# A change to a kernel

A Trainium2 kernel in Tile for eight cores. Each change is traced through the code before it is run; then its result is given, and at the end why.

## The inputs

From the reference program:

~~~python
kernel_name = 'mk_sandwich_d1_jaxref_r8_0aab4e'
~~~

The reference program's inputs, by name, type and shape, before any split over the cores:

~~~text
L0_attn_input_states: bfloat16 [4, 512, 512]
L0_attn_in_proj_w: bfloat16 [18560, 512]
L0_attn_conv_w: bfloat16 [10240, 1, 4]
L0_attn_conv_b: bfloat16 [10240]
L0_attn_dt_bias: bfloat16 [128]
L0_attn_A_log: bfloat16 [128]
L0_attn_D: bfloat16 [128]
L0_attn_norm_w: bfloat16 [8192]
L0_attn_out_w: bfloat16 [512, 8192]
L0_ffn_gate_w: bfloat16 [8, 512]
L0_ffn_base_w: bfloat16 [512, 512]
L0_ffn_base_b: bfloat16 [512]
L0_ffn_lora_A: bfloat16 [8, 16, 512]
L0_ffn_lora_B: bfloat16 [8, 512, 16]
~~~

## The kernel

This version passes the check below.

~~~python
import itertools
import math
import concourse.bass as bass
from concourse import mybir
from concourse.kernels.custom_comms import mesh
F = mybir.dt.float32
B = mybir.dt.bfloat16
ACT = mybir.ActivationFunctionType
OP = mybir.AluOpType
AX = mybir.AxisListType
PSUM = bass.MemoryType.PSUM
DRAM = bass.MemoryType.DRAM
GROUPS = [list(range(8))]
ALL = ("core_a", "core_b", "hbm")
EPS = 1e-5
LOG_FLOOR = 2.0 ** -63
STEP_FLOOR = -104.0
SIG_SHIFT = 29.0 * math.log(2.0)
SIG_SCALE = 2.0 ** 29
def input_shard_spec():
    return {
        "L0_attn_dt_bias": (ALL,),
        "L0_attn_A_log": (ALL,),
        "L0_attn_D": (ALL,),
        "L0_attn_norm_w": (ALL,),
        "L0_attn_out_w": (None, ALL),
    }
def kernel(tc, ins, outs):
    nc = tc.nc
    V, S, PE, PL, SY = nc.vector, nc.scalar, nc.tensor, nc.gpsimd, nc.sync
    x_in = ins["L0_attn_input_states"][:, :, :]
    w_in = ins["L0_attn_in_proj_w"][:, :]
    cw_in = ins["L0_attn_conv_w"][:, :, :].rearrange("c o k -> c (o k)")
    cb_in = ins["L0_attn_conv_b"]
    ow_in = ins["L0_attn_out_w"][:, :]
    out = outs[0]
    from contextlib import ExitStack
    ctx = ExitStack()
    with ctx:
        ctx.enter_context(tc.manual_schedule())
        cst = ctx.enter_context(tc.tile_pool(name="cst", bufs=1))
        wk = ctx.enter_context(tc.tile_pool(name="wk", bufs=2))
        sm = ctx.enter_context(tc.tile_pool(name="sm", bufs=2))
        pq = ctx.enter_context(tc.tile_pool(name="pq", bufs=2, space=PSUM))
        pj = ctx.enter_context(tc.tile_pool(name="pj", bufs=4, space=PSUM))
        drp = ctx.enter_context(tc.tile_pool(name="drp", bufs=1, space=DRAM))
        pid = nc.sync.partition_id()
        def mm(o, l, r, start, stop):
            PE.matmul(o, lhsT=l, rhs=r, start=start, stop=stop)
        def psb(shape):
            return pj.tile(shape, B, tag="pj", name="pjb")
        def psf(shape):
            return pj.tile(shape, F, tag="pj", name="pjf")
        def psb(shape, name="pjb"):
            return pj.tile(shape, B, tag="pj", name=name)
        def psf(shape, name="pjf"):
            return pj.tile(shape, F, tag="pj", name=name)
        def psd(name="dbl"):
            return pq.tile([128, 2, 512], F, tag="dbl", name=name)
        def staging(shape, name):
            return wk.tile(shape, B, tag="E", name=name, bufs=6)
        def small(shape, name):
            return wk.tile(shape, B, tag="wx", name=name, bufs=5)
        xo = small([128, 2, 512], "xo")
        for a in range(2):
            SY.dma_start(out=xo[:, a, :], in_=x_in[2 * a:2 * a + 2, bass.ds(pid * 64, 64), :])
        dtw = small([32, 512], "dtw")
        V.memset(dtw[:], 0.0)
        SY.dma_start(out=dtw[0:16, :], in_=w_in[bass.ds(18432 + pid * 16, 16), :])
        def load4(row0):
            t = staging([128, 4, 512], "w4")
            SY.dma_start(out=t[:], in_=w_in[bass.ds(row0, 512), :].rearrange("(a p) d -> p a d", p=128))
            return t
        w4 = [load4(8192 + pid * 1024)]
        wbc = small([128, 2, 512], "wbc")
        SY.dma_start(out=wbc[:, 0, :], in_=w_in[bass.ds(16384 + pid * 128, 128), :])
        SY.dma_start(out=wbc[:, 1, :], in_=w_in[bass.ds(17408 + pid * 128, 128), :])
        cwn = cst.tile([128, 8, 4], B, name="cwn")
        cwbc = cst.tile([128, 2, 4], B, name="cwbc")
        cbx = cst.tile([128, 10], B, name="cbx")
        hp16 = cst.tile([16, 2], B, name="hp16")
        with nc.allow_non_contiguous_dma(reason="per-channel parameters"):
            SY.dma_start(out=hp16[:, 0:1], in_=ins["L0_attn_dt_bias"][:].rearrange("(p o) -> p o", o=1))
            SY.dma_start(out=hp16[:, 1:2], in_=ins["L0_attn_A_log"][:].rearrange("(p o) -> p o", o=1))
            SY.dma_start(out=cwn[:], in_=cw_in[bass.ds(pid * 1024, 1024), :].rearrange("(m p) k -> p m k", p=128))
            SY.dma_start(out=cwbc[:, 0, :], in_=cw_in[bass.ds(8192 + pid * 128, 128), :])
            SY.dma_start(out=cwbc[0:96, 1, :], in_=cw_in[bass.ds(9216 + pid * 128 + 32, 96), :])
            SY.dma_start(out=cwbc[96:128, 1, :], in_=cw_in[bass.ds(9216 + pid * 128, 32), :])
            SY.dma_start(out=cbx[:, 0:8], in_=cb_in[bass.ds(pid * 1024, 1024)].rearrange("(m p) -> p m", p=128))
            SY.dma_start(out=cbx[:, 8:9], in_=cb_in[bass.ds(8192 + pid * 128, 128)].rearrange("(m p) -> p m", p=128))
            SY.dma_start(out=cbx[:, 9:10], in_=cb_in[bass.ds(9216 + pid * 128, 128)].rearrange("(m p) -> p m", p=128))
        ident = cst.tile([128, 128], B, name="ident")
        PL.memset(ident[:], 1.0)
        PL.affine_select(out=ident[:], in_=ident[:], compare_op=OP.is_equal, fill=0.0, base=0, pattern=[[-1, 128]], channel_multiplier=1)
        maskT = cst.tile([128, 128], B, name="maskT")
        PL.memset(maskT[:], SIG_SCALE)
        PL.affine_select(out=maskT[:], in_=maskT[:], compare_op=OP.is_ge, fill=0.0, base=0, pattern=[[1, 128]], channel_multiplier=-1)
        mreset = wk.tile([128, 512], B, name="mreset", tag="si", bufs=4)
        PL.memset(mreset[:], 1.0)
        PL.memset(mreset[:].rearrange("p (c t) -> p c t", c=4)[:, :, 0:1], 0.0)
        sigb = cst.tile([128, 1], F, name="sigb")
        V.memset(sigb[:], -SIG_SHIFT)
        ones_c = cst.tile([128, 1], B, name="ones_c")
        V.memset(ones_c[:], 1.0)
        ones_r = cst.tile([1, 128], B, name="ones_r")
        V.memset(ones_r[:], 1.0)
        xbp = [cst.tile([128, 2, 516], B, name="xbp%d" % q) for q in range(5)]
        for t in xbp:
            V.memset(t[:, :, 0:4], 0.0)
        nhalf = cst.tile([128, 1], F, name="nhalf")
        V.memset(nhalf[:], -0.5)
        def rsqrt(dst, src):
            PL.tensor_tensor(dst, src, nhalf[0:src.shape[0], :], op=OP.pow)
        def ln_stats(src, rows):
            st = sm.tile([128, 6], F, name="lnst")
            V.bn_stats(st[0:rows], src)
            mv = sm.tile([128, 2], F, name="lnmv")
            V.bn_aggr(mv[0:rows], st[0:rows])
            rs = sm.tile([128, 1], F, name="lnrs")
            ve = sm.tile([128, 1], F, name="lnve")
            V.tensor_scalar(ve[0:rows], mv[0:rows, 1:2], EPS, None, op0=OP.add)
            rsqrt(rs[0:rows], ve[0:rows])
            return mv, rs
        id32 = cst.tile([128, 32], B, name="id32")
        with nc.allow_low_precision(reason="sums of zeros and a one"):
            V.tensor_reduce(out=id32[:], in_=ident[:].rearrange("p (g q) -> p q g", g=4), axis=AX.X, op=OP.add)
        ind = cst.tile([128, 4], F, name="ind")
        V.tensor_reduce(out=ind[:], in_=ident[:].rearrange("p (g q) -> p g q", g=4)[:, :, 3:15].rearrange("p g (h s) -> p h g s", s=3), axis=AX.XY, op=OP.add)
        V.tensor_scalar(ind[:], ind[:], -1.0, None, op0=OP.mult)
        rep = cst.tile([16, 4, 32], B, name="rep")
        V.tensor_copy(rep[:], ident[0:16, None, 0:32].to_broadcast([16, 4, 32]))
        SE = cst.tile([128, 4, 512], B, name="SE")
        MEs = [cst.tile([128, 4, 512], B, name="ME%d" % q) for q in range(2)]
        ev0 = cst.tile([128, 8, 4, 64], B, name="ev0")
        ev1 = cst.tile([128, 8, 4, 192], B, name="ev1")
        def evk(b, k, lo=0, hi=8):
            return ev0[:, lo:hi, k, :] if b == 0 else ev1[:, lo:hi, k, (b - 1) * 64:b * 64]
        own0 = small([128, 4, 64], "own0")
        own1 = small([128, 4, 192], "own1")
        tp0 = [psb([128, 4, 128]) for _ in range(2)]
        with tc.collective(replica_groups=GROUPS, shared_outs=[ev0[:], ev1[:]], sems=2) as cc:
            lns = [ln_stats(xo[:, a, :], 128) for a in range(2)]
            for a in range(2):
                mv, rs = lns[a]
                xn = sm.tile([128, 512], B, name="xn")
                V.tensor_scalar(xn[:], xo[:, a, :], mv[:, 0:1], rs[:, 0:1], op0=OP.subtract, op1=OP.mult)
                for k in range(4):
                    PE.transpose(tp0[a][:, k, :], xn[:, k * 128:(k + 1) * 128], ident[:])
                if a == 0:
                    V.tensor_copy(own0[:], tp0[0][:, :, 0:64])
                    cc.remote_dma_broadcast_einops(ev0[:], own0[:], remote_sem=cc.sems[0], repeat="R p k t -> S p R k t")
                    V.tensor_copy(own1[:, :, 0:64], tp0[0][:, :, 64:128])
            V.tensor_copy(own1[:, :, 64:192], tp0[1][:])
            cc.remote_dma_broadcast_einops(ev1[:], own1[:], remote_sem=cc.sems[1], repeat="R p k t -> S p R k t")
            cc.wait_inc(cc.sems[0], 16, acquire=[ev0[:]])
            cc.wait_inc(cc.sems[1], 16, acquire=[ev1[:]])
        PL.memset(SE[:], 1.0)
        for q in range(2):
            PL.tensor_copy(MEs[q][:], ind[:, :, None].to_broadcast([128, 4, 512]))
        WT = cst.tile([128, 4, 2304], B, name="WT")
        dtT = cst.tile([128, 4, 32], B, name="dtT")
        tpd = psb([128, 4, 32])
        for k in range(4):
            PE.transpose(tpd[:, k, :], dtw[0:32, k * 128:(k + 1) * 128], ident[0:32, 0:32])
        V.tensor_copy(dtT[:], tpd[:])
        php = psf([128, 2])
        mm(php[:], rep[:].rearrange("p b q -> p (b q)"), hp16[:], True, True)
        dtb = cst.tile([128, 1], F, name="dtb")
        V.tensor_copy(dtb[:], php[:, 0:1])
        Aneg = cst.tile([128, 1], F, name="Aneg")
        S.activation(Aneg[:], php[:, 1:2], ACT.Exp)
        V.tensor_scalar(Aneg[:], Aneg[:], -1.0, None, op0=OP.mult)
        def prep_x(wt, g2, a0, both=False):
            tp = psb([128, 2, 4, 128])
            for a in range(2):
                for k in range(4):
                    PE.transpose(tp[:, a, k, :], wt[:, a0 + a, k * 128:(k + 1) * 128], ident[:])
            dst = WT[:, :, g2 * 512:(g2 + 1) * 512].rearrange("p k (j i c) -> p k j i c", j=4, i=4)
            for a in range(2):
                (S.copy if a and both else V.tensor_copy)(dst[:, :, :, a0 + a, :], tp[:, a].rearrange("p k (j c) -> p k j c", j=4))
        def prep_o(wt, m, a0, on_act):
            tp = psb([128, 4, 256])
            for a in range(2):
                for k in range(4):
                    PE.transpose(tp[:, k, a * 128:(a + 1) * 128], wt[:, a0 + a, k * 128:(k + 1) * 128], ident[:])
            (S.copy if on_act else V.tensor_copy)(WT[:, :, m * 128:(m + 2) * 128], tp[:])
        warm = cst.tile([128, 1], F, name="warm")
        S.activation(warm[:], sigb[:], ACT.Softplus)
        tpb = psb([128, 4, 256])
        for a in range(2):
            for k in range(4):
                PE.transpose(tpb[:, k, a * 128:(a + 1) * 128], wbc[:, a, k * 128:(k + 1) * 128], ident[:])
        S.copy(WT[:, :, 1024:1152], tpb[:, :, 0:128])
        V.tensor_copy(WT[:, :, 1152:1248], tpb[:, :, 160:256])
        V.tensor_copy(WT[:, :, 1248:1280], tpb[:, :, 128:160])
        prep_x(w4[0], 0, 0, True)
        prep_x(w4[0], 0, 2, True)
        cb = cst.tile([128, 10], F, name="cb")
        cwx = cst.tile([128, 2, 4, 4], B, name="cwx")
        dgb = cst.tile([128, 8, 32], B, name="dgb")
        dgx = cst.tile([128, 32, 32], B, name="dgx")
        V.tensor_copy(cb[:], cbx[:])
        V.tensor_tensor(dgb[:], id32[:, None, :].to_broadcast([128, 8, 32]),
                        cwbc[:].rearrange("p g k -> p (g k)")[:, :, None].to_broadcast([128, 8, 32]), op=OP.mult)
        for i in range(4):
            for j in range(4):
                V.tensor_copy(cwx[32 * i:32 * i + 32, :, j, :],
                              cwn[32 * j:32 * j + 32].rearrange("p (g i) k -> p g i k", g=2)[:, :, i, :])
        V.tensor_tensor(dgx[:], id32[:, None, :].to_broadcast([128, 32, 32]),
                        cwx[:].rearrange("p g j k -> p (g j k)")[:, :, None].to_broadcast([128, 32, 32]), op=OP.mult)
        def inproj(b, q, role, how):
            if how == "one":
                for a in range(2):
                    inproj1(b, q + a, role, a)
                return
            p = psd("inp")
            for a in range(2):
                for k in range(4):
                    mm(p[:, a, :].rearrange("p (r t) -> p r t", r=8), WT[:, k, (q + a) * 128:(q + a + 1) * 128],
                       evk(b, k), k == 0, k == 3)
            (S.copy if how == "act" else V.tensor_copy)(xbp[role][:, :, 4:516], p[:])
        def inproj1(b, q, role, a, on_act=False):
            p = psf([128, 512], "inp1")
            for k in range(4):
                mm(p[:].rearrange("p (r t) -> p r t", r=8), WT[:, k, q * 128:(q + 1) * 128], evk(b, k), k == 0, k == 3)
            (S.copy if on_act else V.tensor_copy)(xbp[role][:, a, 4:516], p[:])
        inproj(0, 8, 0, "act")
        hold = drp.tile([1, 4], B, name="hold")
        SY.dma_start(out=hold[:], in_=xbp[0][0:1, 0, 4:8])
        w4.append(load4(8192 + pid * 1024 + 512))
        w4.append(load4(pid * 1024))
        w4.append(load4(pid * 1024 + 512))
        dbc = cst.tile([128, 8], B, name="dbc")
        nw = cst.tile([128, 8], B, name="nw")
        with nc.allow_non_contiguous_dma(reason="per-channel parameters"):
            dv = ins["L0_attn_D"][:].rearrange("(m s) -> s m", s=2)
            for sx in range(2):
                SY.dma_start(out=dbc[64 * sx:64 * sx + 64, :], in_=dv[sx:sx + 1, :].to_broadcast([64, 8]))
            SY.dma_start(out=nw[:], in_=ins["L0_attn_norm_w"][:].rearrange("(m p) -> p m", p=128))
        inproj(0, 0, 1, "act")
        pdt = psf([128, 512], "pdt")
        for k in range(4):
            for b in range(4):
                mm(pdt[32 * b:32 * b + 32, :].rearrange("p (r t) -> p r t", r=8), dtT[:, k, :], evk(b, k), k == 0, k == 3)
        zz = wk.tile([128, 2, 512], F, name="zz", tag="E", bufs=6)
        cl = wk.tile([128, 2, 512], F, name="cl", tag="E", bufs=6)
        z, nz, cum, lnd = zz[:, 0, :], zz[:, 1, :], cl[:, 0, :], cl[:, 1, :]
        nz2 = wk.tile([128, 512], F, name="nz2", tag="wx", bufs=5)
        S.activation(nz, pdt[:], ACT.Softplus, bias=dtb[:, 0:1])
        V.tensor_scalar(z, nz, LOG_FLOOR, None, op0=OP.max)
        S.activation(lnd, z, ACT.Ln)
        V.tensor_scalar(nz2[:], nz, Aneg[:, 0:1], STEP_FLOOR, op0=OP.mult, op1=OP.max)
        V.tensor_tensor_scan(cum, mreset[:], nz2[:], 0.0, op0=OP.mult, op1=OP.add)
        P = wk.tile([128, 7, 512], B, name="P", tag="rx", bufs=2)
        dbf = cst.tile([128, 8], F, name="dbf")
        nwf = cst.tile([128, 8], F, name="nwf")
        def split(E_, src, o, tmp):
            E_.tensor_copy(P[:, o, :], src)
            E_.tensor_tensor(tmp, src, P[:, o, :], op=OP.subtract)
            E_.tensor_copy(P[:, o + 1, :], tmp)
            E_.tensor_tensor(P[:, o + 2, :], tmp, P[:, o + 1, :], op=OP.subtract)
        inproj(0, 2, 2, "dve")
        split(PL, cum, 0, nz2[:])
        prep_x(w4[1], 1, 0)
        prep_x(w4[1], 1, 2)
        V.tensor_tensor(z, cum, lnd, op=OP.subtract)
        split(V, z, 3, nz)
        ows = []
        for q in range(2):
            t = staging([128, 2, 1024], "ows")
            SY.dma_start(out=t[:], in_=ow_in[q * 256:(q + 1) * 256, :].rearrange("(a p) d -> p a d", p=128))
            ows.append(t)
        scS = drp.tile([16, 3, 4, 512], B, name="scS")
        scM = drp.tile([16, 4, 4, 512], B, name="scM")
        def scr_store(bs):
            for b in bs:
                SY.dma_start(out=scS[:, :, b, :], in_=P[32 * b:32 * b + 16, 3:6, :])
            for b in bs:
                SY.dma_start(out=scM[:, 0:3, b, :], in_=P[32 * b:32 * b + 16, 0:3, :])
        def load_se(bs):
            for g in range(4):
                SY.dma_start(out=SE[32 * g + 3:32 * g + 15, bs], in_=scS[4 * g:4 * g + 4, :, bs, :].rearrange("h s b t -> (h s) b t"))
        def load_me(b):
            for g in range(4):
                SY.dma_start(out=MEs[b % 2][32 * g:32 * g + 3], in_=scM[4 * g:4 * g + 4, 0:3, b, :].rearrange("h s t -> s h t"))
        def load_ebc(b):
            ebc = wk.tile([128, 8, 384], B, name="ebc", bufs=1)
            sv = scM[:, 3, b, 128:512].rearrange("(m s) t -> s m t", s=2)
            for s in range(2):
                SY.dma_start(out=ebc[64 * s:64 * s + 64], in_=sv[s:s + 1].to_broadcast([64, 8, 384]))
            return ebc
        cu4 = cum.rearrange("p (c t) -> p c t", c=4)
        vv = wk.tile([128, 3, 128], F, name="vv", tag="wx", bufs=5)
        t12 = cst.tile([128, 1], F, name="t12")
        wexp = wk.tile([128, 6, 128], B, name="wexp", tag="wx", bufs=5)
        PAIR = {(0, 1): 0, (1, 2): 1, (2, 3): 2, (0, 2): 3, (1, 3): 4, (0, 3): 5}
        bsh = cst.tile([128, 3], F, name="bsh")
        def logs():
            V.tensor_tensor(vv[:], cu4[:, 0:3, 127:128].to_broadcast([128, 3, 128]), cu4[:, 0:3, :], op=OP.subtract)
            V.tensor_tensor(vv[:], vv[:], lnd.rearrange("p (c t) -> p c t", c=4)[:, 0:3, :], op=OP.add)
            V.tensor_tensor(t12[:], cu4[:, 1, 127:128], cu4[:, 2, 127:128], op=OP.add)
            V.tensor_scalar(bsh[:, 0:1], cu4[:, 1, 127:128], -SIG_SHIFT, None, op0=OP.add)
            V.tensor_scalar(bsh[:, 1:2], cu4[:, 2, 127:128], -SIG_SHIFT, None, op0=OP.add)
            V.tensor_scalar(bsh[:, 2:3], t12[:], -SIG_SHIFT, None, op0=OP.add)
        def decays():
            S.activation(P[:, 6, :], cum, ACT.Sigmoid, bias=sigb[:, 0:1])
            S.activation(wexp[:, 0:3, :], vv[:], ACT.Sigmoid, bias=sigb[:, 0:1])
            S.activation(wexp[:, 3, :], vv[:, 0, :], ACT.Sigmoid, bias=bsh[:, 0:1])
            S.activation(wexp[:, 4, :], vv[:, 1, :], ACT.Sigmoid, bias=bsh[:, 1:2])
            S.activation(wexp[:, 5, :], vv[:, 0, :], ACT.Sigmoid, bias=bsh[:, 2:3])
            for b in range(4):
                SY.dma_start(out=scM[:, 3, b, :], in_=P[32 * b:32 * b + 16, 6, :])
            ebcs[0] = load_ebc(0)
        def decays_T():
            tpw = psb([128, 6, 128])
            for q in range(6):
                PE.transpose(tpw[:, q, :], wexp[:, q, :], ident[:])
            V.tensor_scalar(wT[:], tpw[:], SIG_SCALE, None, op0=OP.mult)
        wT = cst.tile([128, 6, 128], B, name="wT")
        ebcs = {}
        scr_store([0])
        load_se(slice(0, 1))
        load_me(0)
        scr_store([1, 2, 3])
        load_se(slice(1, 4))
        sts = [{} for _ in range(4)]
        def bc_conv(b):
            p = psd("bcc")
            bcT = wk.tile([128, 2, 512], B, name="bcT", bufs=1)
            for k in range(4):
                for i in range(4):
                    for q in range(2):
                        o = 32 * ((i + q) % 4)
                        mm(p[o:o + 32, q, :], dgb[32 * i:32 * i + 32, q * 4 + k, :], xbp[0][32 * i:32 * i + 32, q, k + 1:k + 513], k == 0, k == 3)
            for q in range(2):
                S.activation(bcT[:, q, :], p[:, q, :], ACT.Silu, bias=cb[:, 8 + q:9 + q])
            sts[b]["bcT"] = bcT
        def cbt_unit(b):
            bcT = sts[b]["bcT"]
            cbd = wk.tile([128, 4, 128], B, name="cbd")
            cbo = wk.tile([128, 768], B, name="cbo")
            pd = psf([128, 4, 128], "cbdp")
            for J in range(4):
                mm(pd[:, J, :], bcT[:, 0, J * 128:(J + 1) * 128], bcT[:, 1, J * 128:(J + 1) * 128], J == 0, J == 3)
            V.tensor_tensor(cbd[:], pd[:], maskT[:, None, :].to_broadcast([128, 4, 128]), op=OP.mult)
            po_ = psd("cbop")
            pf = po_[:].rearrange("p a t -> p (a t)")
            mm(pf[:, 0:384], bcT[:, 0, 0:128], bcT[:, 1, 128:512], True, False)
            mm(pf[:, 384:512], bcT[:, 0, 256:384], bcT[:, 1, 384:512], False, True)
            mm(pf[:, 512:768], bcT[:, 0, 128:256], bcT[:, 1, 256:512], True, True)
            S.copy(cbo[:], pf[:, 0:768])
            sts[b]["cbd"], sts[b]["cbo"] = cbd, cbo
        def cbt(b, J, c):
            o = {0: 0, 2: 384, 1: 512}[J] + (c - J - 1) * 128
            return sts[b]["cbo"][:, o:o + 128]
        def E_unit(b, c):
            E = wk.tile([128, 16, 128], B, name="E", tag="E", bufs=6)
            sts[b].setdefault("E", []).append(E)
            qs = [psd("Eps") for _ in range(2)]
            for g in range(4):
                mm(qs[g // 2][:, g % 2, :].rearrange("p (h t) -> p h t", h=4), SE[32 * g:32 * g + 15, b, c * 128:(c + 1) * 128],
                   MEs[b % 2][32 * g:32 * g + 15, :, c * 128:(c + 1) * 128], True, True)
            for hf in range(2):
                S.activation(E[:, hf * 8:hf * 8 + 8].rearrange("p h t -> p (h t)"), qs[hf][:].rearrange("p g t -> p (g t)"), ACT.Sigmoid, bias=sigb[:, 0:1])
        def x_conv(b, g2):
            st = sts[b]
            xT = st["xT", g2] = wk.tile([128, 4, 512], B, name="xT", bufs=2)
            xd = st["xd", g2] = wk.tile([128, 4, 512], B, name="xd", bufs=4)
            qs = [psd("xcv") for _ in range(2)]
            for k in range(4):
                for j in range(4):
                    for i in range(4):
                        mm(qs[i // 2][32 * j:32 * j + 32, i % 2, :], dgx[32 * i:32 * i + 32, (g2 * 4 + j) * 4 + k, :],
                           xbp[1 + 2 * g2 + j // 2][32 * i:32 * i + 32, j % 2, k + 1:k + 513], k == 0, k == 3)
            for i in range(4):
                m = g2 * 4 + i
                S.activation(xT[:, i, :], qs[i // 2][:, i % 2, :], ACT.Silu, bias=cb[:, m:m + 1])
        def xd_unit(b, g2):
            xT, xd = sts[b]["xT", g2], sts[b]["xd", g2]
            for i in range(4):
                m = g2 * 4 + i
                V.tensor_scalar(xd[:, i, :], xT[:, i, :], dbf[:, m:m + 1], None, op0=OP.mult)
        def xt_unit(b, c):
            st = sts[b]
            tp = psb([128, 8, 128], "xtp")
            for m in range(8):
                PE.transpose(tp[:, m, :], st["xT", m // 4][:, m % 4, c * 128:(c + 1) * 128], ident[:])
            xtc = wk.tile([128, 1024], B, name="xt", bufs=6)
            V.tensor_copy(xtc[:], tp[:].rearrange("p m t -> p (m t)"))
            st.setdefault("xt", []).append(xtc)
        def gate(n, hf):
            b, c = divmod(n, 4)
            sg = wk.tile([128, 4, 2, 128], B, name="sg", bufs=3)
            for mp in range(2):
                p = psf([128, 4, 128], "gatep")
                pv = p[:].rearrange("p (m c) t -> p m (c t)", m=2)
                for a in range(2):
                    m = 10 + hf * 4 + mp * 2 + a
                    for k in range(4):
                        mm(pv[:, a, :].rearrange("p (r t) -> p r t", r=4), WT[:, k, m * 128:(m + 1) * 128], evk(b, k, 2 * c, 2 * c + 4),
                           a == 0 and k == 0, a == 1 and k == 3)
                S.activation(sg[:, mp * 2:mp * 2 + 2].rearrange("p m c (s a) -> p (m c) s a", s=8),
                             p[:].rearrange("p m (a s) -> p m s a", s=8), ACT.Silu)
            for q in range(2):
                sts[b]["sg", c + q, hf] = sg[:, :, q, :]
        def wx_unit(n, J):
            b, c = divmod(n, 4)
            if n > 15 or J >= c:
                return
            st = sts[b]
            wx = wk.tile([128, 16, 64], B, name="wx", bufs=5)
            (V if n in (14, 15) and J == c - 1 else PL).tensor_tensor(wx[:], st["xt"][J][:].rearrange("p (h d) -> p h d", h=16),
                             wT[:, PAIR[(J, c)], 32 * b:32 * b + 16, None].to_broadcast([128, 16, 64]), op=OP.mult)
            st.setdefault(("wx", c), {})[J] = wx
        def M_unit(n):
            b, c = divmod(n, 4)
            M = sts[b]["E"][c]
            V.tensor_tensor(M[:], M[:], sts[b]["cbd"][:, c, None, :].to_broadcast([128, 16, 128]), op=OP.mult)
        def inter(n, hf):
            b, c = divmod(n, 4)
            st = sts[b]
            xd = st["xd", hf][:, :, c * 128:(c + 1) * 128]
            if c == 0:
                st["si", c, hf] = xd
                return
            pit = psf([128, 4, 128], "pit")
            for mq in range(4):
                m = hf * 4 + mq
                for J in range(c):
                    mm(pit[:, mq, :], st["wx", c][J][:].rearrange("p h d -> p (h d)")[:, m * 128:(m + 1) * 128], cbt(b, J, c),
                       mq == 0 and J == 0, mq == 3 and J == c - 1)
            si = wk.tile([128, 4, 128], B, name="si", bufs=4)
            V.scalar_tensor_tensor(si[:], pit[:], SIG_SCALE, ebcs[b][:, hf * 4:hf * 4 + 4, c * 128 - 128:c * 128], op0=OP.mult, op1=OP.mult)
            V.tensor_tensor(si[:], si[:], xd, op=OP.add)
            st["si", c, hf] = si[:]
        def y_unit(n, hf):
            b, c = divmod(n, 4)
            st = sts[b]
            M, xt = st["E"][c], st["xt"][c]
            if hf == 0:
                st["gt", c] = wk.tile([128, 8, 128], B, name="gt")
            gt = st["gt", c]
            hs = slice(hf * 4, hf * 4 + 4)
            yp = psf([128, 4, 128], "yp")
            onpe = b == 3
            if onpe:
                mm(yp[:], ident[:], st["si", c, hf], True, False)
            for mq in range(4):
                for s in range(2):
                    h = (hf * 4 + mq) * 2 + s
                    mm(yp[64 * s:64 * s + 64, mq, :], xt[:, h * 64:(h + 1) * 64], M[:, h, :], mq == 0 and not onpe, mq == 3)
            if onpe:
                V.tensor_tensor(gt[:, hs, :].rearrange("p m (s a) -> p m s a", s=8), yp[:].rearrange("p m (a s) -> p m s a", s=8),
                                st["sg", c, hf].rearrange("p m (s a) -> p m s a", s=8), op=OP.mult)
                return
            V.tensor_tensor(gt[:, hs, :].rearrange("p m (s a) -> p m s a", s=8), yp[:].rearrange("p m (a s) -> p m s a", s=8),
                            st["si", c, hf].rearrange("p m (a s) -> p m s a", s=8), op=OP.add)
            V.tensor_tensor(gt[:, hs, :], gt[:, hs, :], st["sg", c, hf], op=OP.mult)
        def sq_unit(n):
            b, c = divmod(n, 4)
            sq = wk.tile([128, 8, 128], B, name="sq", bufs=1)
            S.activation(sq[:], sts[b]["gt", c][:], ACT.Square)
            sts[b]["sq", c] = sq
        def tree_unit(n):
            b, c = divmod(n, 4)
            sq = sts[b]["sq", c]
            for w in (4, 2, 1) if b < 3 else ():
                V.tensor_tensor(sq[:, 0:w, :], sq[:, 0:w, :], sq[:, w:2 * w, :], op=OP.add)
        def pss_unit(n):
            if n < 0:
                return
            b, c = divmod(n, 4)
            pss = psf([128, 1], "pss")
            mr = 1 if b < 3 else 8
            for m in range(mr):
                mm(pss[:], sts[b]["sq", c][:, m, :], ones_c[:], m == 0, m == mr - 1)
            ve = sm.tile([128, 1], F, name="ve")
            V.tensor_scalar(ve[:], pss[:], 1.0 / 1024.0, EPS, op0=OP.mult, op1=OP.add)
            rs = sm.tile([128, 1], F, name="rs")
            rsqrt(rs[:], ve[:])
            sts[b]["rs"] = rs
        def po_unit(n):
            if n < 0:
                return
            b, c = divmod(n, 4)
            po = psf([128, 512], "po")
            for m in range(8):
                mm(po[:], sts[b]["gt", c][:, m, :], owT[:, m, :], m == 0, m == 7)
            sts[b]["po"] = po
        def send_unit(n):
            if n < 0:
                return
            b, c = divmod(n, 4)
            st = sts[b]
            if c == 0:
                st["send"] = wk.tile([128, 4, 512], B, name="send", bufs=1)
            if b == 3:
                S.activation(st["send"][:, c, :], st["po"][:], ACT.Copy, scale=st["rs"][:, 0:1])
            else:
                V.tensor_scalar(st["send"][:, c, :], st["po"][:], st["rs"][:, 0:1], None, op0=OP.mult)
        recv = {}
        def exchange(b):
            lo = 64 * (b % 2)
            if lo == 0:
                recv[b] = wk.tile([128, 8, 512], B, name="recv", tag="rx", bufs=2)
            else:
                recv[b] = recv[b - 1]
            mesh.tile_mesh_alltoall_device(tc, recv[b][lo:lo + 64], sts[b]["send"][:], "R (S a) c o -> S (c a) R o", replica_groups=GROUPS)
        owT = cst.tile([128, 8, 512], B, name="owT")
        def prep_ow(m0):
            tp = psb([128, 2, 512])
            for a in range(2):
                for oq in range(4):
                    PE.transpose(tp[:, a, oq * 128:(oq + 1) * 128], ows[oq // 2][:, oq % 2, (m0 + a) * 128:(m0 + a + 1) * 128], ident[:])
            for a in range(2):
                V.tensor_scalar(owT[:, m0 + a, :], tp[:, a, :], nwf[:, m0 + a:m0 + a + 1], None, op0=OP.mult)
        bwT = cst.tile([128, 4, 512], B, name="bwT")
        glT = cst.tile([128, 4, 136], B, name="glT")
        lbT = cst.tile([128, 512], B, name="lbT")
        bb_r = cst.tile([1, 512], B, name="bb_r")
        def prep_ffn():
            t = staging([128, 4, 512], "bws")
            SY.dma_start(out=t[:], in_=ins["L0_ffn_base_w"][:, :].rearrange("(a p) d -> p a d", p=128))
            t2 = staging([128, 4, 512], "fws")
            SY.dma_start(out=t2[:, 0, :], in_=ins["L0_ffn_lora_A"][:, :, :].rearrange("e r d -> (e r) d"))
            SY.dma_start(out=t2[0:8, 1, :], in_=ins["L0_ffn_gate_w"][:, :])
            with nc.allow_non_contiguous_dma(reason="32-byte runs"):
                for oq in range(4):
                    SY.dma_start(out=t2[:, 2, oq * 128:(oq + 1) * 128].rearrange("p (e r) -> p e r", e=8),
                                 in_=ins["L0_ffn_lora_B"][:, oq * 128:(oq + 1) * 128, :].rearrange("e o r -> o e r"))
            SY.dma_start(out=bb_r[:], in_=ins["L0_ffn_base_b"][:].rearrange("(o n) -> o n", o=1))
            yield
            yield
            for h in range(2):
                tp = psb([128, 4, 256])
                for a in range(2):
                    for k in range(4):
                        PE.transpose(tp[:, k, a * 128:(a + 1) * 128], t[:, 2 * h + a, k * 128:(k + 1) * 128], ident[:])
                V.tensor_copy(bwT[:, :, h * 256:(h + 1) * 256], tp[:])
                yield
            tp = psb([128, 4, 136])
            for k in range(4):
                PE.transpose(tp[:, k, 0:128], t2[:, 0, k * 128:(k + 1) * 128], ident[:])
                PE.transpose(tp[:, k, 128:136], t2[0:8, 1, k * 128:(k + 1) * 128], ident[0:8, 0:8])
            V.tensor_copy(glT[:], tp[:])
            yield
            tp = psb([128, 512])
            for oq in range(4):
                PE.transpose(tp[:, oq * 128:(oq + 1) * 128], t2[:, 2, oq * 128:(oq + 1) * 128], ident[:])
            V.tensor_copy(lbT[:], tp[:])
        def xrows(v, bs):
            return v[bs[0]:bs[-1] + 1].rearrange("b (q r) o -> (b q) r o", r=8)
        xrs = {}
        def load_xr(bs):
            xrs[bs[0]] = wk.tile([64 * len(bs), 512], B, name="xr", tag="xr", bufs=2)
            SY.dma_start(out=xrs[bs[0]][:], in_=xrows(x_in, bs)[:, bass.ds(pid, 1), :].rearrange("q r o -> q (r o)"))
        def stats(src, R):
            st = sm.tile([128, 6], F, name="lnst")
            V.bn_stats(st[0:R], src)
            mv = sm.tile([128, 2], F, name="lnmv")
            V.bn_aggr(mv[0:R], st[0:R])
            ve = sm.tile([128, 1], F, name="lnve")
            V.tensor_scalar(ve[0:R], mv[0:R, 1:2], EPS, None, op0=OP.add)
            rs = sm.tile([128, 1], F, name="lnrs")
            rsqrt(rs[0:R], ve[0:R])
            return mv[0:R, 0:1], rs[0:R, 0:1]
        def ffn(bs):
            last = bs == [2, 3]
            prs = []
            def base():
                prs.append(psf([R, 512]))
                mm(prs[0][:], ones_r[:, 0:R], bb_r[:], True, False)
                for k in range(4):
                    mm(prs[0][:], xnT[:, k, :], bwT[:, k, :], False, False)
            rv = recv[bs[0]]
            R = 64 * len(bs)
            xr = xrs[bs[0]]
            x1 = wk.tile([R, 512], F, name="x1", bufs=1)
            if last:
                pa = psf([R, 512])
                for r in range(8):
                    mm(pa[:], ident[0:R, 0:R], rv[0:R, r, :], r == 0, r == 7)
            else:
                pa = x1
                V.tensor_tensor(rv[:, 0:4, :], rv[:, 0:4, :], rv[:, 4:8, :], op=OP.add)
                yield
                V.tensor_tensor(rv[:, 0:2, :], rv[:, 0:2, :], rv[:, 2:4, :], op=OP.add)
                V.tensor_tensor(x1[:], rv[:, 0, :], rv[:, 1, :], op=OP.add)
            yield
            mu, rs = stats(pa[:], R)
            V.tensor_scalar(x1[:], pa[:], mu, None, op0=OP.subtract)
            V.scalar_tensor_tensor(x1[:], x1[:], rs, xr[:], op0=OP.mult, op1=OP.add)
            yield
            mu, rs = stats(x1[:], R)
            xn = sm.tile([R, 512], B, name="xn")
            V.tensor_scalar(xn[:], x1[:], mu, rs, op0=OP.subtract, op1=OP.mult)
            yield
            tp = psb([128, 4, R])
            for k in range(4):
                PE.transpose(tp[:, k, :], xn[:, k * 128:(k + 1) * 128], ident[0:R, 0:R])
            xnT = wk.tile([128, 4, R], B, name="xnT", bufs=1)
            V.tensor_copy(xnT[:], tp[:])
            yield
            pl = psf([R, 136])
            for k in range(4):
                mm(pl[:], xnT[:, k, :], glT[:, k, :], k == 0, k == 3)
            lg = sm.tile([R, 8], F, name="lg")
            V.tensor_copy(lg[:], pl[:, 128:136])
            low = sm.tile([R, 8, 16], B, name="low")
            V.tensor_copy(low[:], pl[:, 0:128].rearrange("p (e r) -> p e r", e=8))
            mx = sm.tile([R, 8], F, name="mx")
            V.max(out=mx[:], in_=lg[:])
            nh = sm.tile([R, 1], F, name="nh")
            V.tensor_scalar(nh[:], mx[:, 0:1], mx[:, 1:2], -0.5, op0=OP.add, op1=OP.mult)
            th = sm.tile([R, 8], F, name="th")
            S.activation(th[:], lg[:], ACT.Tanh, bias=nh[:, 0:1])
            keep = sm.tile([R, 8], F, name="keep")
            V.tensor_scalar(keep[:], lg[:], mx[:, 1:2], None, op0=OP.is_ge)
            if last:
                base()
            yield
            wf = sm.tile([R, 8], F, name="wf")
            V.scalar_tensor_tensor(wf[:], th[:], 1.0, keep[:], op0=OP.add, op1=OP.mult)
            V.tensor_tensor(low[:], low[:], wf[:, :, None].to_broadcast([R, 8, 16]), op=OP.mult)
            yield
            tl = psb([128, R])
            PE.transpose(tl[:], low[:].rearrange("p e r -> p (e r)"), ident[0:R, 0:R])
            lT = sm.tile([128, R], B, name="lT")
            V.tensor_copy(lT[:], tl[:])
            yield
            if not last:
                base()
            pr = prs[0]
            mm(pr[:], lT[:], lbT[:], False, True)
            yield
            mu, rs = stats(pr[:], R)
            t3 = wk.tile([R, 512], F, name="t3", tag="wx", bufs=5)
            fin = sm.tile([R, 512], B, name="fin", bufs=1)
            V.tensor_scalar(t3[:], pr[:], mu, None, op0=OP.subtract)
            V.scalar_tensor_tensor(fin[:], t3[:], rs, x1[:], op0=OP.mult, op1=OP.add)
            yield
            al = wk.tile([R, 8, 512], B, name="al", tag="rx", bufs=2)
            with tc.collective(replica_groups=GROUPS, shared_outs=[al[:]], sems=2) as cc:
                for q in range(2):
                    rows = slice(64 * q, 64 * q + 64)
                    cc.remote_dma_broadcast_einops(al[rows], fin[rows], remote_sem=cc.sems[q], repeat="R p o -> S p R o")
                for q in range(2):
                    cc.wait_inc(cc.sems[q], 16, acquire=[al[64 * q:64 * q + 64]])
            yield
            for q, b in enumerate(bs):
                SY.dma_start(out=xrows(out, [b]), in_=al[64 * q:64 * q + 64])
        V.tensor_copy(dbf[:], dbc[:])
        V.tensor_copy(nwf[:], nw[:])
        bc_conv(0)
        x_conv(0, 0)
        inproj1(0, 4, 3, 0, True)
        inproj1(0, 5, 3, 1, True)
        prep_o(w4[2], 10, 0, True)
        inproj(0, 6, 4, "one")
        prep_o(w4[2], 12, 2, True)
        xd_unit(0, 0)
        x_conv(0, 1)
        prep_o(w4[3], 14, 0, False)
        prep_o(w4[3], 16, 2, False)
        logs()
        gate(0, 0)
        xd_unit(0, 1)
        gate(0, 1)
        cbt_unit(0)
        xt_unit(0, 0)
        E_unit(0, 0)
        xt_unit(0, 1)
        M_unit(0)
        prep_ow(0)
        inproj1(1, 8, 0, 0)
        E_unit(0, 1)
        M_unit(1)
        decays()
        xt_unit(0, 2)
        xt_unit(0, 3)
        inproj1(1, 9, 0, 1)
        E_unit(0, 2)
        prep_ow(2)
        decays_T()
        wx_unit(1, 0)
        prep_ow(4)
        E_unit(0, 3)
        prep_ow(6)
        load_xr([0, 1])
        load_xr([2, 3])
        inter(0, 0)
        inter(0, 1)
        def G(n, hf):
            if n < 16:
                gate(n, hf)
        def I(n, hf):
            if n < 16:
                inter(n, hf)
        extra = [iter(())]
        def X():
            next(extra[0], None)
        def Mu(n):
            if n < 16:
                M_unit(n)
        def warm_pe(count):
            p = psf([128, 512], "warmp")
            for q in range(count):
                mm(p[:], ident[:], owT[:, q % 8, :], q == 0, q == count - 1)
        f01, f23 = ffn([0, 1]), ffn([2, 3])
        def step01():
            next(f01, None)
        def step23():
            next(f23, None)
        for n in range(16):
            b, c = divmod(n, 4)
            nb = b + 1
            def A(f, *a):
                if nb < 4:
                    f(nb, *a)
            if c == 0 and b < 3:
                load_me(nb)
            if c == 3 and b < 3:
                ebcs[nb] = load_ebc(nb)
            if n == 0:
                extra[0] = prep_ffn()
            if c == 2:
                A(E_unit, 0)
            y_unit(n, 0)
            y_unit(n, 1)
            pss_unit(n - 1)
            sq_unit(n)
            if b == 3:
                if c == 1:
                    G(n + 1, 0)
                if c < 3:
                    I(n + 1, 0)
                    I(n + 1, 1)
            if c == 0 and n > 0:
                A(inproj, 8, 0, "act")
            po_unit(n - 1)
            if c == 3:
                A(x_conv, 1)
            if b < 3 and c < 3:
                I(n + 1, 0)
                I(n + 1, 1)
            if c == 2:
                A(E_unit, 1)
            send_unit(n - 1)
            if c == 0:
                wx_unit(n + 2, 0)
                if b < 3:
                    wx_unit(n + 2, 1)
                if b > 0:
                    exchange(b - 1)
                if b < 3:
                    wx_unit(n + 3, 0)
                X()
                Mu(n + 2)
                A(inproj, 0, 1, "act")
                X()
                A(inproj, 2, 2, "act")
                tree_unit(n)
                X()
                A(bc_conv)
                X()
            elif c == 1:
                if b == 3:
                    wx_unit(n + 2, 0)
                wx_unit(n + 2, 1)
                wx_unit(n + 2, 2)
                A(cbt_unit)
                Mu(n + 2)
                X()
                if b < 3:
                    G(n + 1, 0)
                A(x_conv, 0)
                tree_unit(n)
                X()
                G(n + 1, 1)
                X()
                A(xd_unit, 0)
                X()
                if b == 3:
                    step01()
                    step01()
                    step01()
            elif c == 2:
                X()
                A(inproj1, 4, 3, 0)
                X()
                Mu(n + 2)
                A(inproj1, 5, 3, 1)
                X()
                A(E_unit, 2)
                A(inproj1, 6, 4, 0)
                tree_unit(n)
                X()
                A(inproj1, 7, 4, 1)
                A(E_unit, 3)
                X()
                if b == 3:
                    step01()
            else:
                if n == 15:
                    step01()
                    break
                Mu(n + 2)
                G(n + 1, 0)
                tree_unit(n)
                X()
                A(xd_unit, 1)
                X()
                G(n + 1, 1)
                X()
                A(xt_unit, 0)
                wx_unit(n + 2, 0)
                A(xt_unit, 1)
                X()
                A(xt_unit, 2)
                A(xt_unit, 3)
                if n == 11:
                    wx_unit(14, 1)
                I(n + 1, 0)
                I(n + 1, 1)
                X()
        pss_unit(15)
        po_unit(15)
        send_unit(15)
        exchange(3)
        for _ in extra[0]:
            pass
        for _ in range(5):
            step01()
        warm_pe(6)
        step23()
        step23()
        step23()
        step01()
        step01()
        for _ in f23:
            pass
~~~

## The check

Each version is built for the chip and then run in the instruction-level simulator with its race detector on. The run must end, and the outputs must be finite and agree with the reference within bounds. A version can fail by a data race, a semaphore race, a deadlock, NaN or inf, wrong values, a read of memory that it has not written, or a refusal by the build. The simulator fills memory that was never written with NaN and refuses most reads of bytes that still belong to an earlier tile. Tile gives a tile its slot at its first write; tiles of one tag take their slots in the order in which the code first writes them, while other ready work may be reordered; a deadlock over slots is found when the kernel is built. The race detector takes semaphore waits and drains, with what follows from them, as order. Queue order serves between TensorE's matmuls and transposes, except in the row-tile case below; on another engine it does not order a compute instruction's write after an earlier compute instruction's read, whatever the distance. It also counts as data races, when nothing orders them, two engines on one PSUM bank and 32-partition quadrant, reads included; two matmuls from different row tiles of one tiling mode into one bank and quadrant; and two Pool instructions in which different Q7 cores both read or both write the same 16 partitions, the cores being counted from each operand's start partition. A wait on an engine's compute instruction covers its earlier compute instructions. Most reads of SBUF or PSUM bytes last written under another tensor's name are refused, padding included.

## Change 1, to the kernel above

~~~diff
--- before.py
+++ after.py
@@ -616,8 +616,7 @@
             S.activation(th[:], lg[:], ACT.Tanh, bias=nh[:, 0:1])
             keep = sm.tile([R, 8], F, name="keep")
             V.tensor_scalar(keep[:], lg[:], mx[:, 1:2], None, op0=OP.is_ge)
-            if last:
-                base()
+            base()
             yield
             wf = sm.tile([R, 8], F, name="wf")
             V.scalar_tensor_tensor(wf[:], th[:], 1.0, keep[:], op0=OP.add, op1=OP.mult)
@@ -628,8 +627,6 @@
             lT = sm.tile([128, R], B, name="lT")
             V.tensor_copy(lT[:], tl[:])
             yield
-            if not last:
-                base()
             pr = prs[0]
             mm(pr[:], lT[:], lbT[:], False, True)
             yield
@@ -783,7 +780,6 @@
                 if b == 3:
                     step01()
                     step01()
-                    step01()
             elif c == 2:
                 X()
                 A(inproj1, 4, 3, 0)
@@ -798,8 +794,6 @@
                 A(inproj1, 7, 4, 1)
                 A(E_unit, 3)
                 X()
-                if b == 3:
-                    step01()
             else:
                 if n == 15:
                     step01()
@@ -825,17 +819,12 @@
                 X()
         pss_unit(15)
         po_unit(15)
+        step01()
         send_unit(15)
         exchange(3)
         for _ in extra[0]:
             pass
-        for _ in range(5):
-            step01()
-        warm_pe(6)
-        step23()
-        step23()
-        step23()
-        step01()
-        step01()
+        for step in (step01, step01, step01, step23, step01, step23, step01, step23, step01, step01, step23, step23, step01):
+            step()
         for _ in f23:
             pass
~~~

### Trace

1. The diff, hunk by hunk.
 - Hunk 1, in `ffn`: `base()` now runs for both batches right after `keep`. It touches one `pj` PSUM tile (`prs[0]`), `ones_r`, `bb_r`, `xnT`, `bwT`.
 - Hunk 2: the later `if not last: base()` is removed.
 - Hunk 3: at n = 13 two `step01()` instead of three.
 - Hunk 4: at n = 14 no `step01()`.
 - Hunk 5: one `step01()` between `po_unit(15)` and `send_unit(15)`. After `exchange(3)`, five `step01()`, `warm_pe(6)`, three `step23()` and two `step01()` become an interleaved list of thirteen steps. Among the touched tags: `x1` (bufs=1), `xnT` (bufs=1), `fin` (bufs=1), `lnst`/`lnmv`/`lnve`/`lnrs` (bufs=2), `xn`, `wx`, `rx`, `pj`.

2. Numbering the generator parts. For `f01` (not last): 1 adds on `rv[:, 0:4]`; 2 further adds into `x1`; 3 stats, `x1` normalised and `xr` added; 4 stats, `xn`; 5 `xnT`; 6 `pl` to `keep`, now with `base()`; 7 `wf`, `low`; 8 `tl`, `lT`; 9 last matmul into `pr`; 10 stats, `t3`, `fin`; 11 the `al` collective; 12 the output DMA. For `f23` (last), which lacks the extra yield of the adds: 1 `pa` matmuls; 2 stats on `pa`, first write of `x1`; 3 stats on `x1`, `xn`; 4 `xnT`; 5 `pl` to `keep` and `base()`; 6 `wf`; 7 `lT`; 8 `pr`; 9 `fin`; 10 collective; 11 output.

3. Hunks 1 and 2. `base()` needs `xnT`, written in part 5, and `bwT`, `bb_r` from `prep_ffn`. In `f01`, part 6 now runs in the tail list, after `for _ in extra[0]: pass`, so `bwT` has been written. The group opens with `mm(prs[0][:], ones_r[:, 0:R], bb_r[:], True, False)` and closes at `mm(pr[:], lT[:], lbT[:], False, True)`. Can another start flag clear its bits in between? Each `pj` tile is a live tile of its own: four `pj` slots plus two `dbl` tiles of two banks make 8 banks. The transposes of `tl` and the `pa` group therefore go to other banks, and the group is intact.

4. Hunk 1, `pj` slots. While `pr` of `f01` is open, the list brings `pa` (f23 part 1) and `tl` (f01 part 8), then `tp` of f23 part 4 once `pr` has been used. Live at most: `pr`, `pa`, `tl`, and one predecessor on its way out. Four slots carry that; no cycle comes from PSUM by itself.

5. Hunks 3 and 4. Parts 1 and 2 run at n = 13, where `recv[0]` holds batches 0 and 1 (`exchange(1)` was issued at n = 8). Part 3 now runs at n = 15 through the `if n == 15: step01()` line, with `xr` of key 0 loaded before the loop by `load_xr([0, 1])`. `x1` is written in part 2 and stays live across n = 14. No reader lost its writer.

6. Hunk 5, first line. Part 4 of `f01` takes `lnst`, `lnmv`, `lnve`, `lnrs` and `xn`; `send_unit(15)` reads `st["rs"]` and `st["po"]`, under the other tag `rs` and in `pj`. Nothing overlaps, so the insertion closes.

7. The list by hand, starting with f01 at part 5:
 step01 = 5 (`xnT`), step01 = 6 (`pl`, `base`), step01 = 7, step23 = 1 (`pa`), step01 = 8 (`lT`), step23 = 2 (first write of f23's `x1`), step01 = 9 (`pr`), step23 = 3 (stats and `xn`), step01 = 10 (`fin`), step01 = 11 (collective), step23 = 4 (`xnT`), step23 = 5, step01 = 12. After it, `for _ in f23` runs parts 6 to 11.

8. The single-slot tags over that order. `xnT` (bufs=1): f01's is last read by `base()` in its part 6, and f23's is first written in its part 4, ten places on; it closes. Hunk 1 is what moved that last read ahead. `fin` (bufs=1): f01's last reader is the collective in its part 11, f23's first write is its part 9, after the list; it closes.

9. `x1`: `x1 = wk.tile([R, 512], F, name="x1", bufs=1)`. Is f01's `x1` finished when f23 first writes its own? f01's last read is in part 10: `V.scalar_tensor_tensor(fin[:], t3[:], rs, x1[:], op0=OP.mult, op1=OP.add)`. f23's first write is in part 2: `V.tensor_scalar(x1[:], pa[:], mu, None, op0=OP.subtract)`. The list puts f23 part 2 three places before f01 part 10. The one slot is still owned by f01's tile, so that first write waits for an instruction written later in the code. In the order before the change, f01 had run through part 10 before the first `step23()`, and the question did not arise.

10. Could the scheduler save it by moving f01's part 10 ahead of f23's blocked write? Part 10 is not ready work on its own: it starts with `mu, rs = stats(pr[:], R)`, which takes new `lnst`, `lnmv`, `lnve`, `lnrs` tiles. Between the two stands f23 part 3, `mu, rs = stats(x1[:], R)`, which takes tiles of the same four tags, and its `V.bn_stats(st[0:R], src)` reads f23's `x1`.
 Tiles of one tag are first written in code order, so `lnst` of f01 part 10 must come after `lnst` of f23 part 3. The chain is:
 - f23 part 3 `lnst` needs f23 `x1` written;
 - f23 `x1` needs f01's `x1` released;
 - that release needs f01's `fin` instruction;
 - `fin` needs `rs` of f01 part 10, whose `lnst` must follow f23 part 3's `lnst`.
 This is a closed cycle. If vector work stays in written order, the cycle is shorter still: the write waits on a later instruction of its own queue.

11. Remaining places. `rx` (bufs=2): `al` of f01 follows `recv[0]`, whose last reads are in part 2, and `recv[2]` is still held for `pa`; two slots suffice. `al` of f23 comes after both. Removing `warm_pe(6)` takes away only a scratch `pj` tile. No semaphore is shared anew, since the change leaves the collectives in the same order.

12. Weighing. The accumulation group, `xnT`, `fin`, `pj` and `rx` hold. The single `x1` slot forms a cycle under either reading of the scheduling, and slot deadlocks are found when the kernel is built, before any value is computed. The forecast is a deadlock over `x1`, tied together by the `lnst` order.

Verdict before the run: it deadlocks (chance of passing: 3 in 100).

### Result

The version deadlocked.

~~~text
concourse.bass_interp.DeadlockException: Deadlock detected!
Tile x1_3425 (needed by I-3447, InstTensorScalarPtr from kernel.py::591) is waiting for a slot of tag 'x1' (without tag= or offset=, a tile's tag is its name) of pool 'wk' (bufs=1); all of that tag's slots are held by x1_3211.
If the tiles on a line above must be live at the same time, raise bufs= for their tag or give some of them another tag.
Core 0, ins I-3448, InstTensorScalarPtr from kernel.py::592 deadlocked waiting for instruction I-3447, InstTensorScalarPtr from kernel.py::591 to complete in instruction I-3448
Core 0, ins I-3451, InstBNStats from kernel.py::559 deadlocked waiting for instruction I-3448, InstTensorScalarPtr from kernel.py::592 to complete in instruction I-3451
Core 0, ins I-3453, InstBNStatsAggregate from kernel.py::561 deadlocked waiting for instruction I-3451, InstBNStats from kernel.py::559 to complete in instruction I-3453
Core 0, ins I-3455, InstTensorScalarPtr from kernel.py::563 deadlocked waiting for instruction I-3453, InstBNStatsAggregate from kernel.py::561 to complete in instruction I-3455
Core 0, ins I-3457, InstTensorTensor from kernel.py::113 deadlocked waiting for instruction I-3455, InstTensorScalarPtr from kernel.py::563 to complete in instruction I-3457
Core 0, ins I-3459, InstTensorScalarPtr from kernel.py::596 deadlocked waiting for instruction I-3453, InstBNStatsAggregate from kernel.py::561 to complete in instruction I-3459
Core 0, ins I-3459, InstTensorScalarPtr from kernel.py::596 deadlocked waiting for instruction I-3448, InstTensorScalarPtr from kernel.py::592 to complete in instruction I-3459
Core 0, ins I-3459, InstTensorScalarPtr from kernel.py::596 deadlocked waiting for instruction I-3457, InstTensorTensor from kernel.py::113 to complete in instruction I-3459
Core 0, ins I-3459, InstTensorScalarPtr from kernel.py::596 deadlocked waiting for instruction I-3455, InstTensorScalarPtr from kernel.py::563 to start in instruction I-3459
[cut]
~~~

## Trying a fix

Step 9 found it: I-3447 at line 591, first writer of x1_3425, wants the only 'x1' slot, held by x1_3211, and line 592 waits behind it. Both tiles must be live together; the five 'wx' slots, otherwise used only by `t3` here, can hold the second without new space.

~~~diff
--- before.py
+++ after.py
@@ -576,5 +576,5 @@
             R = 64 * len(bs)
             xr = xrs[bs[0]]
-            x1 = wk.tile([R, 512], F, name="x1", bufs=1)
+            x1 = wk.tile([R, 512], F, name="x1", tag="wx" if last else "x1", bufs=5 if last else 1)
             if last:
                 pa = psf([R, 512])
~~~

The last readers of the earlier `wx` tiles stand in `inter(15, 1)`, before the list, so the second `x1` and both `t3` tiles find free slots among five. At 2048 bytes per partition the tile fits the tag, so SBUF does not grow. The remaining risk is a second fault in the interleaved tail, in `pj`, `rx` or the statistics tags; by code order their last uses precede the reuses, so a pass is likely. Chance of passing: 89 in 100.

The patched version passed the check.

The run confirms that the single `x1` slot was the fault and that the interleaved tail holds with the second tile in `wx`; the patched version was not run on a chip. The patch cures the fault for the check and keeps the whole change. It gives up only a slot of `wx`, shared with `t3`. Moving both the second and the third `step23` of the list behind the first batch's tenth part should also mend it, giving up that part of the interleaving; that order was not run. Moving the second alone would not do, since the third call would then run part 2, still ahead of that tenth part.

## Why change 1 failed

Tiles of one tag are first written in code order, and a tile whose tag has no free slot waits for the release of an earlier one. When that release needs an instruction which must itself come after the waiting write, the build cannot order them. The rule comes from the printed check. The closing half of the ring is the written order of the vector queue, which `tc.manual_schedule()` keeps: the `fin` instruction stands behind the waiting write; the `lnst` order is a second tie. Before the change the first batch had finished its `fin` instruction before the first `step23()`, which protected the single slot.

On a chip. The build stops while the instructions are being ordered, so no program exists and nothing reaches a chip.

The trace in hindsight. Steps 9 and 10 decided it: the single slot, then the order that keeps the later `fin` from overtaking. The message confirms the first half by name.

Step 9's count of three places holds: the list runs f23 2, f01 9, f23 3, f01 10. False in step 8: "f23's is first written in its part 4, ten places on". f01 part 6 is entry 2 and f23 part 4 is entry 11, nine places on.

Step 4's claim about `pj` slots and step 11's about `rx` are borne out by the patched version, which keeps the same list and passes. One reason in step 11 is false, that `recv[2]` "is still held for `pa`" when f01 takes its `al`: the `pa` matmuls are entry 4 of the list and that `al` is entry 10, so two slots suffice all the more.

To carry over. When two generators that use the same tags are interleaved, find for each tag the tile whose slot a new tile must take; with one buffer that is the tile before it. If that tile's last use is written before the new tile's first write, the slot can come free. If it is written later, check whether that use, or anything it needs, must come after the waiting write; if so, the build deadlocks.
